# A change to a kernel

A Trainium2 kernel in raw Bass. Each change is traced through the code before it is run; then its result is given, and at the end why.

## The inputs

The reference program's inputs, by name, type and shape:

~~~text
x: float32 [4, 256, 256]
ctx_512: float32 [4, 256, 64]
mask_SxS2_bk1: bool [256, 256]
mask_BxS2_bf0: bool [4, 256]
g_xattn: float32 [2]
g_ffn: float32 [2]
L0_xattn_Wq: float32 [64, 64]
L0_xattn_Wk: float32 [64, 64]
L0_xattn_gamma_raw: float32 []
L0_ffn_gate_up_proj: float32 [4, 256, 512]
L0_ffn_down_proj: float32 [4, 256, 256]
L1_xattn_Wq: float32 [64, 64]
L1_xattn_bq: float32 [64]
L1_xattn_Wk: float32 [64, 64]
L1_xattn_bk: float32 [64]
L1_ffn_gate_w: float32 [256, 64]
L1_ffn_w_gate: float32 [64, 256, 96]
L1_ffn_w_up: float32 [64, 256, 96]
L1_ffn_w_down: float32 [64, 96, 256]
~~~

## The kernel

This version passes the check below. Parts that the changes do not touch are left out, as marked.

~~~python
from contextlib import ExitStack
import concourse.bass as bass
# ... lines 3 to 8 stand in the diff
EPS = 1e-5
TOP_K_RATIO = 0.3
HEADS0 = 4
TOP_K_EXPERTS = 8
MASKED = -1e35
# ... lines 14 to 19 stand in the diff
    C = ctx_in.shape[2]
    NT = B * S // P
    HB = S // P
    NE0, _, GU = gate_up.shape
    I0 = GU // 2
    KC = D // P
    IC = I0 // P
    T = B * S
    NE, _, I1 = w_gate.shape
    HALF = T // 2
    TOPK = max(1, int(S * TOP_K_RATIO))
    ROUNDS = -(-TOPK // 8)
    SIM_SCALE = 1.0 / (float(C // HEADS0) ** 0.5 * HEADS0)
    SCORE_SCALE = float(C) ** -0.5
# ... lines 34 to 40 stand in the diff
        def sem(name):
            return stack.enter_context(nc.semaphore(name))
        ident = sb("ident", [P, P])
        xs = sb("xs", [P, NT, D])
        ctx_rows = sb("ctx_rows", [P, NT, C])
        ctx_t = sb("ctx_t", [C, T])
        w_rows = sb("w_rows", [C, 4, C])
        w_t = sb("w_t", [C, 4, C])
        bias1 = sb("bias1", [C, 2])
        proj_t = sb("proj_t", [C, 4, T])
# ... lines 51 to 53 left out
        adj = sb("adj", [P, NT, S])
# ... lines 55 to 61 left out
        tg = sb("tg", [P, 4])
# ... lines 63 to 71 left out
        base = sb("base", [P, NT, D])
        xn = sb("xn", [P, NT, D])
        xn_t = sb("xn_t", [P, KC, T])
        gu_w = sb("gu_w", [P, NE0, KC, GU])
        down_w = sb("down_w", [P, NE0, IC, D])
        silu0 = sb("silu0", [P, 2, BANK])
        h0_t = sb("h0_t", [P, 2, IC, T // NE0])
        y0_t = sb("y0_t", [P, KC, T])
        row_max = sb("row_max", [P, NT])
        exp_bias = sb("exp_bias", [P, NT])
        row_sum = sb("row_sum", [P, NT])
        inv_sum = sb("inv_sum", [P, NT])
        live = sb("live", [P, NT])
        router = sb("router", [P, KC, NE])
        l_max = sb("l_max", [P, NT, 8])
        l_neg = sb("l_neg", [P, NT])
        e_top = sb("e_top", [P, NT, 8])
# ... lines 89 to 102 stand in the diff
        bank_filled = sem("bank_filled")
        act_evac, dve_evac = sem("act_evac"), sem("dve_evac")
        tanh_ready = sem("tanh_ready")
        coef_ready = sem("coef_ready")
        dve_step = sem("dve_step")
        pen_step, pen_ready = sem("pen_step"), sem("pen_ready")
        topk_ready, sig_ready, adj_ready = sem("topk_ready"), sem("sig_ready"), sem("adj_ready")
        base_ready = sem("base_ready")
        var_ready, eps_added, rstd_ready = sem("var_ready"), sem("eps_added"), sem("rstd_ready")
        ab_ready = sem("ab_ready")
        xn_ready = sem("xn_ready")
# ... lines 114 to 125 stand in the diff
            return len(fills) - 1
        F_CTX = [add_fill("ctx", "act"), add_fill("ctx", "dve")]
        F_W = add_fill("w", "dve")
        F_PROJ = [add_fill("proj", "act" if i % 2 else "dve") for i in range(4 * 2)]
        F_SIM = [add_fill("sim", "act" if i % 2 else "dve") for i in range(B)]
        F_SCORE = [add_fill("score", "act") for i in range(B)]
        F_ADJT = [add_fill("adjt", "dve") for i in range(B)]
        F_XNT = [add_fill("xnt", "act" if i % 2 else "dve") for i in range(B)]
        F_GU = []
        F_DOWN = []
        for e in range(NE0):
            F_GU.append((add_fill("gate", "act"), add_fill("up", "dve")))
            if e:
                F_DOWN.append(add_fill("down", "act"))
        F_DOWN.append(add_fill("down", "act"))
# ... lines 141 to 147 stand in the diff
            eng.wait_ge(act_evac if who == "act" else dve_evac, n)
        def bank(i):
            return psum[:, i % N_BANKS, :]
        def xn_t_view(k, b, permuted):
            if permuted:
                return xn_t[:, k].rearrange("p (e b g) -> p e b g", e=NE0, b=B)[:, :, b, :]
            return xn_t[:, k, b * S:(b + 1) * S]
# ... lines 155 to 160 stand in the diff
            sp.dma_start(ctx_rows[:], ctx_f).then_inc(ld["ctx"], 16)
            for i, w in enumerate((wq0, wk0, wq1, wk1)):
                sp.dma_start(w_rows[:, i, :], w).then_inc(ld["w"], 16)
            sp.dma_start(bias1[:, 0:1], bq1.rearrange("(c a) -> c a", a=1)).then_inc(ld["bias"], 16)
            sp.dma_start(bias1[:, 1:2], bk1.rearrange("(c a) -> c a", a=1)).then_inc(ld["bias"], 16)
            sp.dma_start(xs[:], x_f).then_inc(ld["x"], 16)
            sp.dma_start(gates[:, 0:2], g_xattn.rearrange("(a n) -> a n", a=1).to_broadcast([P, 2])).then_inc(ld["gates"], 16)
            sp.dma_start(gates[:, 2:4], g_ffn.rearrange("(a n) -> a n", a=1).to_broadcast([P, 2])).then_inc(ld["gates"], 16)
            sp.dma_start(gates[:, 4:5], gamma_raw.to_broadcast([P, 1])).then_inc(ld["gates"], 16)
            sp.dma_start(mask_s8[:], mask_ss.rearrange("(h p) m -> p h m", p=P)).then_inc(ld["ms"], 16)
            sp.dma_start(mask_b8[:].rearrange("p b s -> p (b s)"), mask_bs.rearrange("(a b) s -> a (b s)", a=1).to_broadcast([P, B * S])).then_inc(ld["mb"], 16)
            for e in range(NE0):
                sp.dma_start(gu_w[:, e], gate_up[e].rearrange("(k p) n -> p k n", p=P)).then_inc(ld["gu"], 16)
# ... lines 174 to 196 stand in the diff
        def _(pool):
            pool.memset(ident[:], 0.0).then_inc(ident_zero, 1)
            pool.wait_ge(ident_zero, 1)
            pool.affine_select(out=ident[:], in_=ident[:], compare_op=ALU.not_equal, fill=1.0, base=0,
# ... lines 201 to 206 stand in the diff
            pool.tensor_scalar(pen_b[:], mask_b8[:], MASKED, None, ALU.mult).then_inc(pen_step, 1)
            pool.wait_ge(pen_step, 3)
            def inverse_deviation(n):
                pool.wait_ge(var_ready, NT * (n + 1))
                pool.tensor_scalar(var_eps[:, n], mv[:, n, :, 1], EPS, None, ALU.add).then_inc(eps_added, 1)
                pool.wait_ge(eps_added, n + 1)
                pool.tensor_tensor(rstd[:, n], var_eps[:, n], minus_half[:], ALU.pow).then_inc(rstd_ready, 1)
            inverse_deviation(0)
            for b in range(B):
                for h in range(HB):
# ... lines 217 to 222 stand in the diff
                if i >= N_BANKS:
                    emptied(pe, i - N_BANKS)
            pe.wait_ge(ident_ready, 1)
            pe.wait_ge(ld["ctx"], 16)
            for half in range(2):
                i = F_CTX[half]
                begin(i)
                for t in range(NT // 2):
                    last = pe.transpose(bank(i)[0:C, t * P:(t + 1) * P], ctx_rows[:, half * (NT // 2) + t, :], ident[:])
                last.then_inc(bank_filled, 1)
            pe.wait_ge(ld["w"], 64)
            for i in range(4):
                last = pe.transpose(bank(F_W)[0:C, i * C:(i + 1) * C], w_rows[:, i, :], ident[0:C, 0:C])
            last.then_inc(bank_filled, 1)
# ... lines 237 to 239 left out
            for w in range(4):
                for half in range(2):
                    i = F_PROJ[w * 2 + half]
                    begin(i)
                    pe.matmul(bank(i)[0:C, :], w_t[:, w, :], ctx_t[:, half * HALF:(half + 1) * HALF],
                              start=True, stop=True).then_inc(bank_filled, 1)
            for layer, fill in ((0, F_SIM), (1, F_SCORE)):
                for n in range(4):
                    emptied(pe, F_PROJ[layer * 4 + n])
                for b in range(B):
                    i = fill[b]
                    begin(i)
                    for h in range(HB):
                        t = b * HB + h
                        last = pe.matmul(bank(i)[:, h * S:(h + 1) * S], proj_t[:, 2 * layer, t * P:(t + 1) * P],
                                         proj_t[:, 2 * layer + 1, b * S:(b + 1) * S], start=True, stop=True)
                    last.then_inc(bank_filled, 1)
            for b in range(B):
# ... lines 258 to 260 left out
                for h in range(HB):
                    for m in range(HB):
                        last = pe.transpose(bank(i)[:, h * S + m * P:h * S + (m + 1) * P],
                                            adj[:, b * HB + m, h * P:(h + 1) * P], ident[:])
                last.then_inc(bank_filled, 1)
            def transpose_normed(fill, ready):
                for b in range(B):
                    i = fill[b]
                    begin(i)
                    pe.wait_ge(xn_ready, ready + HB * (b + 1))
                    for k in range(KC):
                        for h in range(HB):
                            last = pe.transpose(bank(i)[:, k * S + h * P:k * S + (h + 1) * P],
                                                xn[:, b * HB + h, k * P:(k + 1) * P], ident[:])
                    last.then_inc(bank_filled, 1)
# ... lines 276 to 280 left out
            TE = T // NE0
            def expert_down0(e):
# ... lines 283 to 285 left out
                for hc in range(KC):
                    for ic in range(IC):
                        last = pe.matmul(bank(i)[:, hc * TE:(hc + 1) * TE], down_w[:, e, ic, hc * P:(hc + 1) * P],
                                         h0_t[:, e % 2, ic, :], start=ic == 0, stop=ic == IC - 1)
                last.then_inc(bank_filled, 1)
            for e in range(NE0):
                for part in range(2):
                    i = F_GU[e][part]
                    begin(i)
                    for ic in range(IC):
                        for k in range(KC):
                            c = part * I0 + ic * P
                            last = pe.matmul(bank(i)[:, ic * TE:(ic + 1) * TE], gu_w[:, e, k, c:c + P],
                                             xn_t[:, k, e * TE:(e + 1) * TE], start=k == 0, stop=k == KC - 1)
                    last.then_inc(bank_filled, 1)
# ... lines 301 to 305 left out
            for b in range(B):
                i = F_YT[b]
                begin(i)
                for h in range(HB):
                    for k in range(KC):
                        t = b * HB + h
                        last = pe.transpose(bank(i)[:, h * D + k * P:h * D + (k + 1) * P],
                                            y0_t[:, k, t * P:(t + 1) * P], ident[:])
                last.then_inc(bank_filled, 1)
            transpose_normed(F_XNT2, NT)
            pe.wait_ge(ld["router"], 16)
            for b in range(B):
                i = F_LOGIT[b]
                begin(i)
                for h in range(HB):
                    t = b * HB + h
                    for k in range(KC):
# ... lines 323 to 367 stand in the diff
            act.activation(tg[:], gates[:, 0:4], ACT.Tanh).then_inc(tanh_ready, 1)
            act.activation(gam[:], gates[:, 4:5], ACT.Sigmoid).then_inc(tanh_ready, 1)
            def filled(i):
                act.wait_ge(bank_filled, i + 1)
            filled(F_CTX[0])
            act.copy(ctx_t[:, 0:HALF], bank(F_CTX[0])[0:C, :]).then_inc(act_evac, 1)
            for n in (1, 3, 5, 7):
                w, half = n // 2, n % 2
                i = F_PROJ[n]
                filled(i)
                dst = proj_t[:, w, half * HALF:(half + 1) * HALF]
                if w < 2:
                    act.copy(dst, bank(i)[0:C, :]).then_inc(act_evac, 1)
                else:
                    act.wait_ge(ld["bias"], 32)
                    act.activation(dst, bank(i)[0:C, :], ACT.Identity, bias=bias1[:, w - 2:w - 1]).then_inc(act_evac, 1)
            for b in (1, 3):
                filled(F_SIM[b])
                act.mul(sim[:, b * HB:(b + 1) * HB, :].rearrange("p h s -> p (h s)"), bank(F_SIM[b]), SIM_SCALE).then_inc(act_evac, 1)
            for b in range(B):
                filled(F_SCORE[b])
                act.mul(scores[:, b * HB:(b + 1) * HB, :].rearrange("p h s -> p (h s)"), bank(F_SCORE[b]), SCORE_SCALE).then_inc(act_evac, 1)
            for b in range(B):
                emptied(act, F_SIM[b])
                act.activation(adj[:, b * HB:(b + 1) * HB, :], sim[:, b * HB:(b + 1) * HB, :], ACT.Sigmoid).then_inc(sig_ready, 1)
            act.wait_ge(ab_ready, 1)
            for t in range(NT):
                act.activation(base[:, t], xs[:, t], ACT.Identity, bias=a_shift[:, t:t + 1], scale=a_scale[:, t:t + 1]).then_inc(base_ready, 1)
            def evacuate_xnt(fill, permuted):
                for b in (1, 3):
                    filled(fill[b])
                    for k in range(KC):
                        last = act.copy(xn_t_view(k, b, permuted), xn_bank_view(fill[b], k, permuted))
                    last.then_inc(act_evac, 1)
            evacuate_xnt(F_XNT, True)
            def evacuate_down(e):
                filled(F_DOWN[e])
                for k in range(KC):
                    last = act.copy(y0_t[:, k].rearrange("p (n e) -> p e n", e=NE0)[:, e],
                                    bank(F_DOWN[e])[:, k * (T // NE0):(k + 1) * (T // NE0)])
                last.then_inc(act_evac, 1)
            for e in range(NE0):
# ... lines 410 to 412 left out
                act.activation(silu0[:, e % 2], bank(F_GU[e][0]), ACT.Silu).then_inc(act_evac, 1)
# ... lines 414 to 416 left out
            for t in range(NT):
                act.wait_ge(ebias_ready, t + 1)
                act.activation(work[:, t], work[:, t], ACT.Exp, bias=exp_bias[:, t:t + 1], scale=rstd[:, 2, t:t + 1],
                               accum_out=row_sum[:, t:t + 1]).then_inc(exp_ready, 1)
            evacuate_xnt(F_XNT2, False)
            for b in range(B):
                filled(F_LOGIT[b])
                act.copy(e_rest[:, b * HB:(b + 1) * HB].rearrange("p h n -> p (h n)"), bank(F_LOGIT[b])[:, 0:HB * NE]).then_inc(act_evac, 1)
# ... lines 425 to 438 stand in the diff
            def link(ins):
                steps[0] += 1
                ins.then_inc(dve_step, 1)
                dve.wait_ge(dve_step, steps[0])
            def filled(i):
                dve.wait_ge(bank_filled, i + 1)
            def statistics(n):
                for t in range(NT):
                    last = dve.bn_stats(stats[:, t], xs[:, t])
                link(last)
                for t in range(NT):
                    dve.bn_aggr(mv[:, n, t], stats[:, t]).then_inc(var_ready, 1)
            filled(F_CTX[1])
            dve.tensor_copy(ctx_t[:, HALF:T], bank(F_CTX[1])[0:C, :]).then_inc(dve_evac, 1)
            filled(F_W)
            dve.tensor_copy(w_t[:].rearrange("p w c -> p (w c)"), bank(F_W)[0:C, 0:4 * C]).then_inc(dve_evac, 1)
            for n in (0, 2, 4, 6):
                w, half = n // 2, n % 2
# ... lines 457 to 459 left out
                if w < 2:
                    dve.tensor_copy(dst, bank(i)[0:C, :]).then_inc(dve_evac, 1)
                else:
                    dve.wait_ge(ld["bias"], 32)
                    dve.tensor_scalar(dst, bank(i)[0:C, :], bias1[:, w - 2:w - 1], None, ALU.add).then_inc(dve_evac, 1)
            for b in (0, 2):
                filled(F_SIM[b])
                dve.tensor_scalar(sim[:, b * HB:(b + 1) * HB, :].rearrange("p h s -> p (h s)"), bank(F_SIM[b]), SIM_SCALE, None,
                                  ALU.mult).then_inc(dve_evac, 1)
# ... lines 469 to 478 left out
            dve.tensor_tensor(a_shift[:], a_shift[:], mv[:, 0, :, 0], ALU.mult).then_inc(ab_ready, 1)
            for t in range(NT):
# ... lines 481 to 488 left out
                dve.scalar_tensor_tensor(out=adj[:, t], in0=sim[:, t], scalar=kth, in1=adj[:, t], op0=ALU.is_ge,
                                         op1=ALU.mult).then_inc(adj_ready, 1)
            for b in range(B):
                two = slice(b * HB, (b + 1) * HB)
                filled(F_ADJT[b])
                dve.tensor_tensor(adj[:, two].rearrange("p h s -> p (h s)"), adj[:, two].rearrange("p h s -> p (h s)"),
                                  bank(F_ADJT[b]), ALU.add).then_inc(dve_evac, 1)
                emptied(dve, F_ADJT[b])
                dve.wait_ge(base_ready, HB * (b + 1))
                last = dve.scalar_tensor_tensor(out=xs[:, two], in0=adj[:, two], scalar=coef[:, 1:2], in1=base[:, two],
                                                op0=ALU.mult, op1=ALU.add)
            link(last)
            def normalise(n):
                dve.wait_ge(rstd_ready, n + 1)
                for t in range(NT):
                    dve.tensor_scalar(xn[:, t], xs[:, t], mv[:, n, t, 0:1], rstd[:, n, t:t + 1], ALU.subtract,
                                      ALU.mult).then_inc(xn_ready, 1)
            def evacuate_xnt(fill, permuted):
                for b in (0, 2):
                    filled(fill[b])
                    for k in range(KC):
                        last = dve.tensor_copy(xn_t_view(k, b, permuted), xn_bank_view(fill[b], k, permuted))
                    last.then_inc(dve_evac, 1)
# ... lines 512 to 515 left out
            for e in range(NE0):
                emptied(dve, F_GU[e][0])
                filled(F_GU[e][1])
                if e >= 2:
                    dve.wait_ge(bank_filled, F_DOWN[e - 2] + 1)
                dve.tensor_tensor(h0_t[:, e % 2].rearrange("p i t -> p (i t)"), silu0[:, e % 2], bank(F_GU[e][1]),
                                  ALU.mult).then_inc(dve_evac, 1)
                emptied(dve, F_GU[e][1])
                dve.sem_inc(h0_ready, 1)
            for b in range(B):
                two = slice(b * HB, (b + 1) * HB)
                filled(F_YT[b])
                last = dve.scalar_tensor_tensor(out=xs[:, two].rearrange("p h s -> p (h s)"), in0=bank(F_YT[b]),
                                                scalar=tg[:, 2:3], in1=xs[:, two].rearrange("p h s -> p (h s)"),
                                                op0=ALU.mult, op1=ALU.add).then_inc(dve_evac, 1)
# ... lines 531 to 536 left out
            for t in range(NT):
                link(dve.scalar_tensor_tensor(out=work[:, t], in0=xs[:, t], scalar=mv[:, 2, t, 0:1], in1=scores[:, t],
                                              op0=ALU.subtract, op1=ALU.mult))
                link(dve.tensor_tensor_reduce(out=work[:, t], in0=work[:, t], in1=pen[:, t], scale=1.0, scalar=2 * MASKED,
                                              op0=ALU.add, op1=ALU.max, accum_out=row_max[:, t:t + 1]))
                dve.scalar_tensor_tensor(out=exp_bias[:, t:t + 1], in0=row_max[:, t:t + 1], scalar=-1.0,
                                         in1=rstd[:, 2, t:t + 1], op0=ALU.mult, op1=ALU.mult).then_inc(ebias_ready, 1)
            link(dve.tensor_scalar(live[:], row_max[:], MASKED / 2, None, ALU.is_gt))
            dve.wait_ge(exp_ready, NT)
            link(dve.tensor_tensor(row_sum[:], row_sum[:], live[:], ALU.mult))
            link(dve.reciprocal(inv_sum[:], row_sum[:]))
            link(dve.scalar_tensor_tensor(out=inv_sum[:], in0=inv_sum[:], scalar=tg[:, 1:2], in1=live[:], op0=ALU.mult, op1=ALU.mult))
            for t in range(NT):
# ... lines 550 to 555 stand in the diff
            evacuate_xnt(F_XNT2, False)
            emptied(dve, F_LOGIT[B - 1])
            for t in range(NT):
                last = dve.max(l_max[:, t], e_rest[:, t])
            link(last)
            dve.tensor_scalar(l_neg[:], l_max[:, :, 0], -1.0, None, ALU.mult).then_inc(l_neg_ready, 1)
            for t in range(NT):
# ... lines 563 to 594 stand in the diff
def kernel(**inputs):
    import numpy as _np
    import concourse.bacc as _bacc
    from concourse import mybir as _mybir
    from concourse.bass_utils import run_bass_kernel_spmd as _run
    nc = _bacc.Bacc("TRN2", target_bir_lowering=False, num_devices=1)
    arrays, args = {}, []
    for name in _INS:
# ... lines 603 to 606 left out
        args.append(nc.dram_tensor(f"in_{name}", a.shape, _mybir.dt.from_np(a.dtype), kind="ExternalInput").ap())
# ... lines 608 to 612 left out
~~~

## The check

Each version is built for the chip and then run in the instruction-level simulator with its race detector on. The run must end, and the outputs must be finite and agree with the reference within bounds. A version can fail by a data race, a semaphore race, a deadlock, NaN or inf, wrong values, a read of memory that it has not written, or a refusal by the build. The simulator fills memory that was never written with NaN and refuses most reads of bytes that still belong to an earlier tile.

## Change 1, to the kernel above

~~~diff
--- before.py
+++ after.py
@@ -3,6 +3,9 @@
 from concourse import mybir
 F32 = mybir.dt.float32
 U8 = mybir.dt.uint8
+BF16 = mybir.dt.bfloat16
+I32 = mybir.dt.int32
+U32 = mybir.dt.uint32
 ALU = mybir.AluOpType
 ACT = mybir.ActivationFunctionType
 P = 128
@@ -14,6 +17,9 @@
 REMOVED = -3e38
 N_BANKS = 8
 BANK = 512
+LANES = 4
+PARTS = 3
+N_COLS = 2 + PARTS
 def gated_layers_kernel(nc, x, ctx_in, mask_ss, mask_bs, g_xattn, g_ffn, wq0, wk0, gamma_raw, gate_up, down,
                         wq1, bq1, wk1, bk1, router_w, w_gate, w_up, w_down, out):
     B, S, D = x.shape
@@ -34,7 +40,11 @@
     x_f = x.rearrange("b s d -> (b s) d").rearrange("(t p) d -> p t d", p=P)
     out_f = out.rearrange("b s d -> (b s) d").rearrange("(t p) d -> p t d", p=P)
     ctx_f = ctx_in.rearrange("b s d -> (b s) d").rearrange("(t p) d -> p t d", p=P)
-    rw_dram = nc.dram_tensor("routing_weights_t", [NE, T], F32, kind="Internal").ap()
+    MIN_QUADS = T * TOP_K_EXPERTS // P // LANES
+    MAX_QUADS = P // LANES
+    MAX_COUNT_TILES = T // P
+    xn_dram = nc.dram_tensor("normed_rows", [T + P, D], F32, kind="Internal").ap()
+    sums_dram = [nc.dram_tensor(f"expert_sums{n}", [T + P, D], F32, kind="Internal").ap() for n in range(2)]
     with ExitStack() as stack:
         def sb(name, shape, dt=F32):
             return stack.enter_context(nc.sbuf_tensor(name, shape, dt))
@@ -89,14 +99,41 @@
         e_val = sb("e_val", [P, NT, NE])
         e_rest = sb("e_rest", [P, NT, NE])
         rw = sb("rw", [P, NT, NE])
-        rw_t = sb("rw_t", [NE, T])
-        wg = sb("wg", [P, 2, KC, I1])
-        wu = sb("wu", [P, 2, KC, I1])
-        wd = sb("wd", [I1, 2, D])
-        rwb = sb("rwb", [I1, 2, T])
-        zeros = sb("zeros", [P, BANK])
-        silu1 = sb("silu1", [I1, 2, HALF])
-        h1_t = sb("h1_t", [I1, 2, T])
+        zeros = sb("zeros", [P, 2 * BANK])
+        chosen = sb("chosen", [P, NT, NE], BF16)
+        before = sb("before", [P, P], BF16)
+        ones_b = sb("ones_b", [P, P], BF16)
+        ones_f = sb("ones_f", [P, P])
+        rank = sb("rank", [P, NT, NE])
+        w_rest = sb("w_rest", [P, NT, NE])
+        w_parts = sb("w_parts", [P, NT, NE, PARTS], BF16)
+        n_tiles = sb("n_tiles", [P, NE])
+        n_tiles_i = sb("n_tiles_i", [P, 2, NE], I32)
+        tiles_end = sb("tiles_end", [P, NE])
+        list_scratch = sb("list_scratch", [P, 2, NE])
+        row_id = sb("row_id", [P, 1])
+        empty_row = sb("empty_row", [P, 1])
+        slot_id = sb("slot_id", [P, P], BF16)
+        tile_of = sb("tile_of", [P, 4])
+        tile_diag = sb("tile_diag", [P, 2, P])
+        first_rank = sb("first_rank", [P, P])
+        expert_of = sb("expert_of", [1, P], I32)
+        n_quads = sb("n_quads", [1, 4], I32)
+        local = sb("local", [P, 2, NT])
+        one_hot = sb("one_hot", [P, 2, NT, P], BF16)
+        cols = sb("cols", [P, 2, NT, N_COLS], BF16)
+        slot_cols = sb("slot_cols", [P, LANES, N_COLS])
+        slot_w = sb("slot_w", [P, LANES])
+        gather_at = sb("gather_at", [P, LANES], U32)
+        scatter_at = sb("scatter_at", [P, LANES], U32)
+        x_slots = sb("x_slots", [P, LANES, D])
+        x_slots_t = sb("x_slots_t", [P, 2, KC, P])
+        wg = sb("wg", [P, LANES, KC, I1])
+        wu = sb("wu", [P, LANES, KC, I1])
+        wd = sb("wd", [I1, LANES, D])
+        silu1 = sb("silu1", [I1, 2, P])
+        h1_t = sb("h1_t", [I1, 2, P])
+        y_slots = sb("y_slots", [P, LANES, D])
         psum = stack.enter_context(nc.psum_tensor("psum", [P, N_BANKS, BANK], F32))
         ld = {n: sem("ld_" + n) for n in ("x", "ctx", "w", "bias", "gates", "ms", "mb", "gu", "down", "router")}
         ident_zero, ident_ready = sem("ident_zero"), sem("ident_ready")
@@ -114,12 +151,18 @@
         silu0_ready, h0_ready = sem("silu0_ready"), sem("h0_ready")
         ebias_ready, exp_ready = sem("ebias_ready"), sem("exp_ready")
         l_neg_ready, e_ready, rw_ready = sem("l_neg_ready"), sem("e_ready"), sem("rw_ready")
-        rw_stored, x3_ready = sem("rw_stored"), sem("x3_ready")
-        w_landed = [sem("w_landed0"), sem("w_landed1")]
-        w_used, gu_filled, up_used = sem("w_used"), sem("gu_filled"), sem("up_used")
-        zeros_ready = sem("zeros_ready")
-        silu1_ready, h_ready = sem("silu1_ready"), sem("h_ready")
-        acc_done, out_ready, stored = sem("acc_done"), sem("out_ready"), sem("stored")
+        zeros_ready, consts_ready = sem("zeros_ready"), sem("consts_ready")
+        scratch_zeroed, x3_ready, x3_stored, xn_stored = sem("scratch_zeroed"), sem("x3_ready"), sem("x3_stored"), sem("xn_stored")
+        chosen_ready, diag_ready, lists_ready = sem("chosen_ready"), sem("diag_ready"), sem("lists_ready")
+        cols_ready, list_filled, list_copied, idx_ready = sem("cols_ready"), sem("list_filled"), sem("list_copied"), sem("idx_ready")
+        gathered = [sem(f"gathered{n}") for n in range(LANES)]
+        w_landed = [sem(f"w_landed{n}") for n in range(LANES)]
+        scattered = [sem(f"scattered{n}") for n in range(2)]
+        xt_filled, xt_copied, gu_filled = sem("xt_filled"), sem("xt_copied"), sem("gu_filled")
+        silu1_ready, h_ready, y_filled, y_ready = sem("silu1_ready"), sem("h_ready"), sem("y_filled"), sem("y_ready")
+        local_ready = sem("local_ready")
+        gathers_begun, scatters_begun = sem("gathers_begun"), sem("scatters_begun")
+        sums_loaded, out_ready, stored = sem("sums_loaded"), sem("out_ready"), sem("stored")
         fills = []
         def add_fill(name, engine):
             fills.append((name, engine))
@@ -141,7 +184,9 @@
         F_YT = [add_fill("yt", "dve") for i in range(B)]
         F_XNT2 = [add_fill("xnt2", "act" if i % 2 else "dve") for i in range(B)]
         F_LOGIT = [add_fill("logit", "act") for i in range(B)]
-        F_RWT = [add_fill("rwt", "act" if i % 2 else "dve") for i in range(2)]
+        F_RANK = add_fill("rank", "dve")
+        F_COUNT = add_fill("count", "dve")
+        F_TILES = add_fill("tiles", "dve")
         def emptied(eng, i):
             who = fills[i][1]
             n = sum(1 for f in fills[:i + 1] if f[1] == who)
@@ -155,6 +200,28 @@
         def xn_bank_view(i, k, permuted):
             src = bank(i)[:, k * S:(k + 1) * S]
             return src.rearrange("p (g e) -> p e g", e=NE0) if permuted else src
+        def need(eng, semaphore, n):
+            if not (isinstance(n, int) and n <= 0):
+                eng.wait_ge(semaphore, n)
+        class Tile:
+            def __init__(self, quad, lane):
+                self.quad, self.lane = quad, lane
+                self.j = quad * LANES + lane
+                self.two = lane % 2
+                self.pair = quad * 2 + lane // 2
+            def later(self, n):
+                return Tile(self.quad + (self.lane + n) // LANES, (self.lane + n) % LANES)
+        def over_tiles(eng, slot):
+            eng.wait_ge(lists_ready, 1)
+            inner_quads = eng.value_load(n_quads[0:1, 0:1], min_val=MIN_QUADS - 2, max_val=MAX_QUADS - 2)
+            for lane in range(LANES):
+                slot(Tile(0, lane), None)
+            with eng.Fori(1, inner_quads + 1) as quad:
+                for lane in range(LANES):
+                    slot(Tile(quad, lane), None)
+            for lane in range(LANES):
+                slot(Tile(inner_quads + 1, lane), LANES - 1 - lane)
+            return inner_quads + 1
         block = stack.enter_context(nc.Block())
         @block.sync
         def _(sp):
@@ -174,23 +241,28 @@
             for e in range(NE0):
                 sp.dma_start(down_w[:, e], down[e].rearrange("(k p) n -> p k n", p=P)).then_inc(ld["down"], 16)
             sp.dma_start(router[:], router_w.rearrange("(k p) n -> p k n", p=P)).then_inc(ld["router"], 16)
-            emptied(sp, F_RWT[0])
-            emptied(sp, F_RWT[1])
-            sp.dma_start(rw_dram, rw_t[:]).then_inc(rw_stored, 16)
-            sp.wait_ge(rw_stored, 16)
-            def load(e, k, used):
-                if used is not None:
-                    sp.wait_ge(w_used, used)
-                sp.dma_start(wg[:, k], w_gate[bass.ds(e, 1)].rearrange("a (k p) n -> p (a k) n", p=P)).then_inc(w_landed[k], 16)
-                sp.dma_start(wu[:, k], w_up[bass.ds(e, 1)].rearrange("a (k p) n -> p (a k) n", p=P)).then_inc(w_landed[k], 16)
-                sp.dma_start(wd[:, k], w_down[bass.ds(e, 1)].rearrange("a p n -> p (a n)")).then_inc(w_landed[k], 16)
-                sp.dma_start(rwb[:, k], rw_dram[bass.ds(e, 1), :].to_broadcast([I1, T])).then_inc(w_landed[k], 16)
-            load(0, 0, None)
-            load(1, 1, None)
-            with sp.Fori(1, NE // 2) as i:
-                load(2 * i, 0, 2 * i - 1)
-                load(2 * i + 1, 1, 2 * i)
-            sp.wait_ge(out_ready, NT // 2)
+            sp.wait_ge(zeros_ready, 1)
+            z_rows = zeros[:, 0:2 * BANK].rearrange("p (r d) -> p r d", d=D)
+            for n in range(NT // 4):
+                sp.dma_start(sums_dram[1][n * 4 * P:(n + 1) * 4 * P, :].rearrange("(p r) d -> p r d", p=P), z_rows).then_inc(scratch_zeroed, 16)
+            for rows in (sums_dram[0], sums_dram[1], xn_dram):
+                sp.dma_start(rows[T:T + P, :], zeros[:, 0:D]).then_inc(scratch_zeroed, 16)
+            sp.wait_ge(x3_ready, 1)
+            sp.dma_start(sums_dram[0][0:T, :].rearrange("(t p) d -> p t d", p=P), xs[:]).then_inc(x3_stored, 16)
+            sp.wait_ge(xn_ready, 2 * NT)
+            sp.dma_start(xn_dram[0:T, :].rearrange("(t p) d -> p t d", p=P), xn[:]).then_inc(xn_stored, 16)
+            def load_weights(tile, left):
+                need(sp, y_filled, tile.j - LANES + 1)
+                e = sp.value_load(expert_of[0:1, bass.ds(tile.j, 1)], min_val=0, max_val=NE - 1)
+                n = tile.lane
+                sp.dma_start(wg[:, n], w_gate[bass.ds(e, 1)].rearrange("a (p k) n -> p (a k) n", p=P)).then_inc(w_landed[n], 16)
+                sp.dma_start(wu[:, n], w_up[bass.ds(e, 1)].rearrange("a (p k) n -> p (a k) n", p=P)).then_inc(w_landed[n], 16)
+                sp.dma_start(wd[:, n], w_down[bass.ds(e, 1)].rearrange("a p n -> p (a n)")).then_inc(w_landed[n], 16)
+            last_quad = over_tiles(sp, load_weights)
+            for n in range(2):
+                sp.wait_ge(scattered[n], last_quad * 32 + 32)
+                sp.dma_start((base, adj)[n][:], sums_dram[n][0:T, :].rearrange("(t p) d -> p t d", p=P)).then_inc(sums_loaded, 16)
+            sp.wait_ge(out_ready, 1)
             sp.dma_start(out_f, xs[:]).then_inc(stored, 16)
             sp.wait_ge(stored, 16)
         @block.gpsimd
@@ -201,6 +273,16 @@
                                pattern=[[-1, P]], channel_multiplier=1).then_inc(ident_ready, 1)
             pool.memset(zeros[:], 0.0).then_inc(zeros_ready, 1)
             pool.memset(minus_half[:], -0.5).then_inc(pen_step, 1)
+            pool.memset(ones_b[:], 1.0).then_inc(consts_ready, 1)
+            pool.memset(ones_f[:], 1.0).then_inc(consts_ready, 1)
+            pool.iota(row_id[:], [[0, 1]], base=0, channel_multiplier=1, allow_small_or_imprecise_dtypes=True).then_inc(consts_ready, 1)
+            pool.iota(empty_row[:], [[0, 1]], base=T, channel_multiplier=1, allow_small_or_imprecise_dtypes=True).then_inc(consts_ready, 1)
+            pool.iota(slot_id[:], [[1, P]], base=0, channel_multiplier=0, allow_small_or_imprecise_dtypes=True).then_inc(consts_ready, 1)
+            for n in range(2):
+                pool.iota(cols[:, n, :, 1], [[P, NT]], base=-T, channel_multiplier=0, allow_small_or_imprecise_dtypes=True).then_inc(consts_ready, 1)
+            pool.wait_ge(consts_ready, 7)
+            pool.affine_select(out=before[:], in_=ones_b[:], compare_op=ALU.is_gt, fill=0.0, base=0,
+                               pattern=[[1, P]], channel_multiplier=-1).then_inc(consts_ready, 1)
             pool.wait_ge(ld["ms"], 16)
             pool.tensor_scalar(pen_s[:], mask_s8[:], MASKED, None, ALU.mult).then_inc(pen_step, 1)
             pool.wait_ge(ld["mb"], 16)
@@ -217,6 +299,28 @@
                     pool.tensor_tensor(pen[:, b * HB + h], pen_s[:, h], pen_b[:, b], ALU.add).then_inc(pen_ready, 1)
             for n in range(1, 4):
                 inverse_deviation(n)
+            pool.wait_ge(scratch_zeroed, 16 * (NT // 4 + 3))
+            pool.wait_ge(x3_stored, 16)
+            pool.wait_ge(xn_stored, 16)
+            def gather(tile):
+                need(pool, xt_filled, tile.j - LANES + 1)
+                pool.wait_ge(idx_ready, tile.j + 1)
+                pool.sem_inc(gathers_begun, 1)
+                pool.indirect_dma_start(x_slots[:, tile.lane, :], None, xn_dram,
+                                        bass.IndirectOffsetOnAxis(ap=gather_at[:, tile.lane:tile.lane + 1], axis=0)).then_inc(gathered[tile.lane], 16)
+            def scatter(tile):
+                pool.wait_ge(y_ready, tile.j + 1)
+                need(pool, scattered[tile.two], tile.pair * 16)
+                pool.sem_inc(scatters_begun, 1)
+                pool.indirect_dma_start(sums_dram[tile.two], bass.IndirectOffsetOnAxis(ap=scatter_at[:, tile.lane:tile.lane + 1], axis=0),
+                                        y_slots[:, tile.lane, :], None, compute_op=ALU.add).then_inc(scattered[tile.two], 16)
+            def slot(tile, left):
+                if left is None or left >= 3:
+                    gather(tile.later(3))
+                scatter(tile)
+            for n in range(3):
+                gather(Tile(0, n))
+            over_tiles(pool, slot)
         @block.tensor
         def _(pe):
             def begin(i):
@@ -323,45 +427,63 @@
                         last = pe.matmul(bank(i)[:, h * NE:(h + 1) * NE], xn_t[:, k, t * P:(t + 1) * P], router[:, k, :],
                                          start=k == 0, stop=k == KC - 1)
                 last.then_inc(bank_filled, 1)
-            for half in range(2):
-                i = F_RWT[half]
-                begin(i)
-                pe.wait_ge(rw_ready, (half + 1) * NT // 2)
-                for t in range(NT // 2):
-                    last = pe.transpose(bank(i)[0:NE, t * P:(t + 1) * P], rw[:, half * NT // 2 + t, :], ident[:])
-                last.then_inc(bank_filled, 1)
-            emptied(pe, F_RWT[0])
-            emptied(pe, F_RWT[1])
+            pe.wait_ge(chosen_ready, 1)
+            pe.wait_ge(consts_ready, 8)
+            begin(F_RANK)
+            rank_ps = bank(F_RANK).rearrange("p (t e) -> p t e", t=NT)
+            pe.matmul(rank_ps, before[:], chosen[:], start=True, stop=False)
+            for t in range(NT - 1):
+                last = pe.matmul(rank_ps[:, t + 1:NT, :], ones_b[:], chosen[:, t:t + 1, :].to_broadcast([P, NT - 1 - t, NE]),
+                                 start=False, stop=t == NT - 2)
+            last.then_inc(bank_filled, 1)
+            begin(F_COUNT)
+            for t in range(NT):
+                last = pe.matmul(bank(F_COUNT)[:, 0:NE], ones_b[:], chosen[:, t, :], start=t == 0, stop=t == NT - 1)
+            last.then_inc(bank_filled, 1)
+            begin(F_TILES)
+            pe.wait_ge(diag_ready, 1)
+            pe.matmul(bank(F_TILES)[:, 0:2 * P], ones_f[:], tile_diag[:].rearrange("p n j -> p (n j)"), start=True, stop=True).then_inc(bank_filled, 1)
+            emptied(pe, F_TILES)
             emptied(pe, F_LOGIT[B - 1])
-            pe.wait_ge(zeros_ready, 1)
-            for n in range(4):
-                pe.matmul(psum[:, 4 + n, :], zeros[:, 0:P], zeros[:], start=True, stop=False, skip_group_check=True)
-            def gate_up1(e, k, pair, first=False):
-                pe.wait_ge(w_landed[k], 64 * pair + 64)
-                for half in range(2):
-                    if not first:
-                        pe.wait_ge(up_used, 2 * e + half - 1)
-                    for part, w in enumerate((wg, wu)):
-                        for c in range(KC):
-                            last = pe.matmul(psum[0:I1, 2 * half + part, :], w[:, k, c, :],
-                                             xn_t[:, c, half * HALF:(half + 1) * HALF],
-                                             start=c == 0, stop=c == KC - 1)
-                    last.then_inc(gu_filled, 1)
-            def down1(e, k, signal=None):
-                pe.wait_ge(h_ready, 2 * e + 2)
+            def slot_lists(tile):
+                pe.wait_ge(cols_ready, tile.j + 1)
+                need(pe, list_copied, tile.j - 1)
                 for t in range(NT):
-                    last = pe.matmul(psum[:, 4 + t // 2, (t % 2) * D:(t % 2 + 1) * D], h1_t[:, k, t * P:(t + 1) * P],
-                                     wd[:, k, :], start=False, stop=signal is not None, skip_group_check=True)
-                last.then_inc(signal or w_used, 1)
-            gate_up1(0, 0, 0, first=True)
-            gate_up1(1, 1, 0)
-            down1(0, 0)
-            with pe.Fori(1, NE // 2) as i:
-                gate_up1(2 * i, 0, i)
-                down1(2 * i - 1, 1)
-                gate_up1(2 * i + 1, 1, i)
-                down1(2 * i, 0)
-            down1(NE - 1, 1, acc_done)
+                    last = pe.matmul(psum[:, tile.two, 0:N_COLS], one_hot[:, tile.two, t, :], cols[:, tile.two, t, :],
+                                     start=t == 0, stop=t == NT - 1)
+                last.then_inc(list_filled, 1)
+            def transpose_slots(tile):
+                pe.wait_ge(gathered[tile.lane], tile.quad * 16 + 16)
+                need(pe, xt_copied, tile.j - 1)
+                for k in range(KC):
+                    last = pe.transpose(psum[:, 2 + tile.two, k * P:(k + 1) * P],
+                                        x_slots[:, tile.lane, :].rearrange("p (n k) -> p k n", k=KC)[:, k, :], ident[:])
+                last.then_inc(xt_filled, 1)
+            def gate_up1(tile):
+                pe.wait_ge(xt_copied, tile.j + 1)
+                pe.wait_ge(w_landed[tile.lane], tile.quad * 48 + 48)
+                need(pe, h_ready, tile.j - 1)
+                for part, w in enumerate((wg, wu)):
+                    for k in range(KC):
+                        last = pe.matmul(psum[0:I1, 4 + tile.two, part * P:(part + 1) * P], w[:, tile.lane, k, :],
+                                         x_slots_t[:, tile.two, k, :], start=k == 0, stop=k == KC - 1)
+                last.then_inc(gu_filled, 1)
+            def down1(tile):
+                pe.wait_ge(h_ready, tile.j + 1)
+                need(pe, y_ready, tile.j - 1)
+                pe.matmul(psum[:, 6 + tile.two, 0:D], h1_t[:, tile.two, :], wd[:, tile.lane, :],
+                          start=True, stop=True).then_inc(y_filled, 1)
+            def slot(tile, left):
+                gate_up1(tile)
+                if left is None or left >= 3:
+                    slot_lists(tile.later(3))
+                if left is None or left >= 1:
+                    transpose_slots(tile.later(1))
+                down1(tile)
+            for n in range(3):
+                slot_lists(Tile(0, n))
+            transpose_slots(Tile(0, 0))
+            over_tiles(pe, slot)
         @block.scalar
         def _(act):
             act.wait_ge(ld["gates"], 48)
@@ -425,14 +547,30 @@
             for t in range(NT):
                 act.wait_ge(l_neg_ready, 1)
                 act.activation(e_val[:, t], e_rest[:, t], ACT.Exp, bias=l_neg[:, t:t + 1]).then_inc(e_ready, 1)
-            filled(F_RWT[1])
-            act.copy(rw_t[:, HALF:T], bank(F_RWT[1])[0:NE, :]).then_inc(act_evac, 1)
-            def silu_halves(e):
-                for half in range(2):
-                    act.wait_ge(gu_filled, 2 * e + half + 1)
-                    act.activation(silu1[:, half], psum[0:I1, 2 * half, :], ACT.Silu).then_inc(silu1_ready, 1)
-            with act.Fori(0, NE) as e:
-                silu_halves(e)
+            def copy_lists(tile):
+                need(act, idx_ready, tile.j - LANES + 1)
+                act.wait_ge(list_filled, tile.j + 1)
+                act.copy(slot_cols[:, tile.lane, :], psum[:, tile.two, 0:N_COLS]).then_inc(list_copied, 1)
+            def copy_slots_t(tile):
+                need(act, gu_filled, tile.j - 1)
+                act.wait_ge(xt_filled, tile.j + 1)
+                act.copy(x_slots_t[:, tile.two].rearrange("p k n -> p (k n)"), psum[:, 2 + tile.two, 0:D]).then_inc(xt_copied, 1)
+            def slot(tile, left):
+                act.wait_ge(gu_filled, tile.j + 1)
+                need(act, h_ready, tile.j - 1)
+                act.activation(silu1[:, tile.two], psum[0:I1, 4 + tile.two, 0:P], ACT.Silu).then_inc(silu1_ready, 1)
+                if left is None or left >= 3:
+                    copy_lists(tile.later(3))
+                if left is None or left >= 1:
+                    copy_slots_t(tile.later(1))
+                act.wait_ge(y_filled, tile.j + 1)
+                need(act, scattered[tile.two], (tile.pair - 1) * 16)
+                act.activation(y_slots[:, tile.lane, :], psum[:, 6 + tile.two, 0:D], ACT.Copy,
+                               scale=slot_w[:, tile.lane:tile.lane + 1]).then_inc(y_ready, 1)
+            for n in range(3):
+                copy_lists(Tile(0, n))
+            copy_slots_t(Tile(0, 0))
+            over_tiles(act, slot)
         @block.vector
         def _(dve):
             steps = [0]
@@ -550,6 +688,7 @@
                 last = dve.scalar_tensor_tensor(out=xs[:, t], in0=work[:, t], scalar=inv_sum[:, t:t + 1], in1=xs[:, t],
                                                 op0=ALU.mult, op1=ALU.add)
             link(last)
+            dve.sem_inc(x3_ready, 1)
             statistics(3)
             dve.wait_ge(var_ready, 4 * NT)
             normalise(3)
@@ -563,32 +702,89 @@
                 dve.wait_ge(e_ready, t + 1)
                 link(dve.max(e_top[:, t], e_val[:, t]))
                 link(dve.match_replace(e_rest[:, t], e_top[:, t], e_val[:, t], -1.0))
+                dve.tensor_scalar(chosen[:, t], e_rest[:, t], 0.0, None, ALU.is_lt)
                 link(dve.scalar_tensor_tensor(out=e_rest[:, t], in0=e_rest[:, t], scalar=0.0, in1=e_val[:, t], op0=ALU.is_lt,
                                               op1=ALU.mult, accum_out=l_neg[:, t:t + 1]))
                 link(dve.reciprocal(l_max[:, t, 0:1], l_neg[:, t:t + 1]))
-                dve.tensor_scalar(rw[:, t], e_rest[:, t], l_max[:, t, 0:1], None, ALU.mult).then_inc(rw_ready, 1)
-            filled(F_RWT[0])
-            dve.tensor_copy(rw_t[:, 0:HALF], bank(F_RWT[0])[0:NE, :]).then_inc(dve_evac, 1)
-            def weigh(e, k, pair, first):
-                dve.wait_ge(w_landed[k], 64 * pair + 64)
-                if not first:
-                    dve.wait_ge(w_used, e - 1)
-                for half in range(2):
-                    dve.wait_ge(silu1_ready, 2 * e + half + 1)
-                    cols = slice(half * HALF, (half + 1) * HALF)
-                    dve.tensor_tensor(h1_t[:, k, cols], silu1[:, half], psum[0:I1, 2 * half + 1, :], ALU.mult).then_inc(up_used, 1)
-                    dve.wait_ge(up_used, 2 * e + half + 1)
-                    dve.tensor_tensor(h1_t[:, k, cols], h1_t[:, k, cols], rwb[:, k, cols], ALU.mult).then_inc(h_ready, 1)
-            weigh(0, 0, 0, True)
-            weigh(1, 1, 0, True)
-            with dve.Fori(1, NE // 2) as i:
-                weigh(2 * i, 0, i, False)
-                weigh(2 * i + 1, 1, i, False)
-            dve.wait_ge(acc_done, 1)
-            for n in range(NT // 2):
-                two = xs[:, 2 * n:2 * n + 2].rearrange("p h s -> p (h s)")
-                dve.scalar_tensor_tensor(out=two, in0=psum[:, 4 + n, :], scalar=tg[:, 3:4], in1=two, op0=ALU.mult,
-                                         op1=ALU.add).then_inc(out_ready, 1)
+                link(dve.tensor_scalar(rw[:, t], e_rest[:, t], l_max[:, t, 0:1], tg[:, 3:4], ALU.mult, ALU.mult))
+            dve.sem_inc(chosen_ready, 1)
+            link(dve.tensor_copy(w_parts[:, :, :, 0], rw[:]))
+            link(dve.tensor_tensor(w_rest[:], rw[:], w_parts[:, :, :, 0], ALU.subtract))
+            link(dve.tensor_copy(w_parts[:, :, :, 1], w_rest[:]))
+            link(dve.tensor_tensor(w_rest[:], w_rest[:], w_parts[:, :, :, 1], ALU.subtract))
+            link(dve.tensor_copy(w_parts[:, :, :, 2], w_rest[:]))
+            filled(F_RANK)
+            link(dve.scalar_tensor_tensor(out=rank[:].rearrange("p t e -> p (t e)"), in0=bank(F_RANK), scalar=1.0,
+                                          in1=chosen[:].rearrange("p t e -> p (t e)"), op0=ALU.add, op1=ALU.mult))
+            dve.tensor_scalar(rank[:], rank[:], -1.0, None, ALU.add).then_inc(dve_evac, 1)
+            filled(F_COUNT)
+            dve.tensor_scalar(n_tiles_i[:, 0], bank(F_COUNT)[:, 0:NE], float(P - 1), None, ALU.add).then_inc(dve_evac, 1)
+            emptied(dve, F_COUNT)
+            link(dve.tensor_scalar(n_tiles_i[:, 1], n_tiles_i[:, 0], 7, None, ALU.arith_shift_right))
+            link(dve.tensor_copy(n_tiles[:], n_tiles_i[:, 1]))
+            link(dve.memset(list_scratch[:], 0.0))
+            link(dve.tensor_tensor_scan(tiles_end[:], n_tiles[:], list_scratch[:, 0], 0.0, ALU.add, ALU.add))
+            dve.wait_ge(consts_ready, 8)
+            link(dve.tensor_scalar(list_scratch[:, 0], tiles_end[:], row_id[:], 0.0, ALU.is_le, ALU.add, accum_out=tile_of[:, 0:1]))
+            link(dve.scalar_tensor_tensor(out=list_scratch[:, 1], in0=tiles_end[:], scalar=row_id[:], in1=n_tiles[:],
+                                          op0=ALU.is_le, op1=ALU.mult, accum_out=tile_of[:, 1:2]))
+            link(dve.tensor_tensor(tile_of[:, 1:2], row_id[:], tile_of[:, 1:2], ALU.subtract))
+            link(dve.tensor_scalar(tile_of[:, 2:3], tile_of[:, 0:1], float(NE), float(MAX_COUNT_TILES), ALU.is_ge, ALU.mult))
+            link(dve.tensor_tensor(tile_of[:, 1:2], tile_of[:, 1:2], tile_of[:, 2:3], ALU.add))
+            link(dve.tensor_scalar(tile_of[:, 0:1], tile_of[:, 0:1], float(NE - 1), None, ALU.min))
+            link(dve.tensor_scalar(tile_of[:, 1:2], tile_of[:, 1:2], float(P), None, ALU.mult))
+            for n in range(2):
+                last = dve.tensor_scalar(tile_diag[:, n], ident[:], tile_of[:, n:n + 1], None, ALU.mult)
+            last.then_inc(diag_ready, 1)
+            link(dve.tensor_scalar(n_tiles_i[0:1, 0, 0:1], tiles_end[0:1, NE - 1:NE], float(LANES - 1), None, ALU.add))
+            link(dve.tensor_scalar(n_tiles_i[0:1, 1, 0:1], n_tiles_i[0:1, 0, 0:1], 2, None, ALU.arith_shift_right))
+            link(dve.tensor_scalar(n_quads[0:1, 0:1], n_tiles_i[0:1, 1, 0:1], 2.0, None, ALU.subtract))
+            filled(F_TILES)
+            dve.tensor_copy(first_rank[:], bank(F_TILES)[:, P:2 * P])
+            dve.tensor_copy(expert_of[:], bank(F_TILES)[0:1, 0:P]).then_inc(dve_evac, 1)
+            emptied(dve, F_TILES)
+            dve.sem_inc(lists_ready, 1)
+            def prepare(tile):
+                need(dve, list_filled, tile.j - 1)
+                two = tile.two
+                e = dve.value_load(expert_of[0:1, bass.ds(tile.j, 1)], min_val=0, max_val=NE - 1)
+                dve.tensor_tensor(local[:, two], rank[:, :, bass.ds(e, 1)].rearrange("p t a -> p (t a)"),
+                                  first_rank[:, bass.ds(tile.j, 1)].to_broadcast([P, NT]), ALU.subtract).then_inc(local_ready, 1)
+                dve.wait_ge(local_ready, tile.j + 1)
+                dve.tensor_scalar(cols[:, two, :, 0], local[:, two], -1.0, row_id[:], ALU.mult, ALU.add)
+                dve.tensor_copy(cols[:, two, :, 2:N_COLS], w_parts[:, :, bass.ds(e, 1), :].rearrange("p t a n -> p t (a n)"))
+                for t in range(NT):
+                    last = dve.tensor_scalar(one_hot[:, two, t, :], slot_id[:], local[:, two, t:t + 1], None, ALU.is_equal)
+                last.then_inc(cols_ready, 1)
+            def slot_rows(tile):
+                n = tile.lane
+                dve.wait_ge(list_copied, tile.j + 1)
+                need(dve, y_ready, tile.j - LANES + 1)
+                need(dve, gathered[n], tile.quad * 16)
+                dve.scalar_tensor_tensor(out=slot_w[:, n:n + 1], in0=slot_cols[:, n, 2:3], scalar=slot_cols[:, n, 3:4],
+                                         in1=slot_cols[:, n, 4:5], op0=ALU.add, op1=ALU.add)
+                dve.scalar_tensor_tensor(out=gather_at[:, n:n + 1], in0=slot_cols[:, n, 0:1], scalar=empty_row[:],
+                                         in1=slot_cols[:, n, 1:2], op0=ALU.add, op1=ALU.add).then_inc(idx_ready, 1)
+            def slot(tile, left):
+                n = tile.lane
+                need(dve, scattered[tile.two], (tile.pair - 1) * 16)
+                dve.tensor_copy(scatter_at[:, n:n + 1], gather_at[:, n:n + 1])
+                dve.wait_ge(silu1_ready, tile.j + 1)
+                need(dve, y_filled, tile.j - 1)
+                dve.tensor_tensor(h1_t[:, tile.two], silu1[:, tile.two], psum[0:I1, 4 + tile.two, P:2 * P], ALU.mult).then_inc(h_ready, 1)
+                if left is None or left >= 3:
+                    slot_rows(tile.later(3))
+                if left is None:
+                    prepare(tile.later(4))
+            prepare(Tile(0, 0))
+            prepare(Tile(0, 1))
+            for n in range(3):
+                slot_rows(Tile(0, n))
+                if n < 2:
+                    prepare(Tile(0, n + 2))
+            over_tiles(dve, slot)
+            dve.wait_ge(sums_loaded, 32)
+            dve.tensor_tensor(xs[:], base[:], adj[:], ALU.add).then_inc(out_ready, 1)
 _INS = ["x", "ctx_512", "mask_SxS2_bk1", "mask_BxS2_bf0", "g_xattn", "g_ffn", "L0_xattn_Wq", "L0_xattn_Wk",
         "L0_xattn_gamma_raw", "L0_ffn_gate_up_proj", "L0_ffn_down_proj", "L1_xattn_Wq", "L1_xattn_bq", "L1_xattn_Wk",
         "L1_xattn_bk", "L1_ffn_gate_w", "L1_ffn_w_gate", "L1_ffn_w_up", "L1_ffn_w_down"]
~~~

### Trace

1. Hunks, in order.
 - Dtypes BF16, I32, U32; constants LANES=4, PARTS=3, N_COLS=5.
 - DRAM: `rw_dram` goes; `xn_dram` and two `sums_dram`, each [T+P, D], come.
 - SBUF: dense buffers (`rw_t`, `rwb`) go; rank, list, slot and four-lane weight buffers come; `zeros` doubles.
 - Semaphores replaced. F_RWT is replaced by F_RANK, F_COUNT, F_TILES, all "dve".
 - Helpers `need`, `Tile`, `over_tiles`.
 - sync: zeroes and stores scratch, loads weights per tile, reloads sums into `base` and `adj`.
 - gpsimd: constants, gathers, accumulating scatters.
 - tensor: rank/count/tiles matmuls, then banks 0-1 lists, 2-3 transposes, 4-5 gate/up, 6-7 down.
 - scalar: list copies, transposed copies, Silu, weighted output.
 - vector: x3 signal, `chosen`, list building, `prepare`, `slot_rows`, `slot`, final add.

2. Sizes. `xs = adj*coef + base` forces S=D; `rank_ps` splits one 512-column bank into NT x NE. With B=4, S=256: T=1024, NT=8, KC=2, NE=64. There are 8192 (token, expert) pairs, so tiles number at least 64 and at most 127. Quads are 16 to 32, and `n_quads` holds 14 to 30, inside `MIN_QUADS - 2` and `MAX_QUADS - 2`. The SBUF total cannot be formed, as lines 51 to 71 are partly left out.

3. Constants. `consts_ready` gets two memsets, three iotas and two `cols` iotas, 7, then `before` makes 8. `pen_step` still reaches 3. `before[k,m]` is 1 where m-k > 0, so `before.T @ chosen` counts earlier rows in the same 128; `ones_b` matmuls add earlier row tiles. `chosen` is written without a wait, but a later `link` on the in-order vector queue precedes `dve.sem_inc(chosen_ready, 1)`.

4. Does the F_RANK accumulation lose bits? The first matmul has `start=True` over all 512 columns, clearing the bank's bits and setting them everywhere. The seven others add on `t+1:NT`. The Trainium skill's PSUM page makes this an add per element. One oddity: columns of t=0 see only `stop=False`, and `skip_group_check=True`, used in the removed seeding, is absent. The bank gets one start and one final stop before it is read, and the skill says `last_mm` has no effect on hardware. How the group check treats sub-regions is not shown, so this stays a residual risk.

5. Rank and lists. `(count+1)*chosen - 1` gives -1 for unchosen pairs. `n_tiles = (count+127)>>7`; the scan gives inclusive ends. Partition j then counts ends <= j (expert) and subtracts the tiles before it. Tiles past the end get +8, thus first rank >= 1024, above any rank 1023; the expert is clamped to 63. Diagonal times ones broadcasts both rows. Each in-place step is linked, except the one on `rank`, which `emptied(dve, F_COUNT)` covers; `emptied(dve, F_TILES)` precedes `lists_ready`. Fill counts agree: three dve fills, three `dve_evac` increments.

6. Slot columns. A match has local = slot s. Column 0 sums to p-s, within ±127 and exact in bf16; column 1 is 128t-1024, also exact. Then `gather_at` = (p-s)+(1024+s)+(128t-1024) = 128t+p. An empty slot gives 1024+s, at most 1151 of 1152 rows. Three bf16 parts rebuild the fp32 weight. Each scatter's indices are distinct, which the skill's DMA page requires of accumulate-add.

7. DRAM contents. Two zero DMAs of 512 rows plus three pads give 80 = `16 * (NT // 4 + 3)`. `xs` is stored after `x3_ready`, `xn` after 16. gpsimd waits for all three before gathering. Same-parity scatters are serial through `need(pool, scattered[tile.two], tile.pair * 16)`; the two parities use different tensors. No read-modify-write overlaps another.

8. Prologue. vector: prepare 0, 1; slot_rows 0; prepare 2 (`list_filled`>=1); slot_rows 1; prepare 3 (>=2); slot_rows 2 (`list_copied`>=3). tensor: slot_lists(2) needs `cols_ready`>=3 and `list_copied`>=1, both available. Gather 0 needs `idx_ready`>=1. No cycle.

9. Middle trip, j=20 (quad 5, lane 0, pair 10). tensor gate_up needs `xt_copied`>=21, `w_landed[0]`>=288 = 6*48, `h_ready`>=19. slot_lists(23) needs prepare(23), done at the end of vector slot 19. transpose(21) needs `gathered[1]`>=96; gather(21) was issued in pool slot 18, whose slot_rows(21) needs `y_ready`>=18, tile 17. down1 needs `h_ready`>=21. Each wait points to earlier work, so the pipe moves.

10. Reuse. Lane buffers: weights wait `y_filled`>=17 (tile 16); `x_slots` waits on the transpose of j-4; `slot_w` on `y_ready`; `gather_at` on `gathered`; `y_slots` and `scatter_at` on `scattered`>=144, nine scatters, tile 16 being index 8. Pair buffers: `one_hot` and `cols` on `list_filled` of j-2, `x_slots_t` on `gu_filled`, `h1_t` on `y_filled`, `silu1` on `h_ready`. Every PSUM refill waits for its reader, so PE never writes a bank during its evacuation. In banks 4-5 the second `start` clears bits, not the finished gate data.

11. Does `scatter_at` read `gather_at` on vector with no wait on `idx_ready`? The skill's vector page says a same-engine read-after-write needs one. For tile j the write is in slot(j-3). In slot(j-1), `silu1_ready`>=j implies PE's gate_up(j-1), which follows down1(j-2) and its `h_ready`>=j-1. That increment is from slot(j-2), later on the same in-order queue than the write. This covers the last quad also: N+3 is written in slot N, confirmed through h of N+1. For j=0 and 1, slot_rows(2) and slot_rows(3) wait on lists whose `cols_ready` came from prepare(2) and prepare(3), after the writes. Closed.

12. Last trips. Lane 0 of the last quad (left=3) handles lists, rows and gather for N+3; lanes 0-2 transpose the next; `prepare` stops at the preceding quad, which made N..N+3. sync waits `last_quad * 32 + 32`, two scatters of 16 per parity per quad. Then `sums_loaded` 32 and the final add; `xs` was read long before through `x3_stored`.

13. Semaphores and operands. A wait on 16q of `gathered` or `scattered` cannot be met by a later DMA, since that one is issued only after the earlier one completes or after the wait's own consequence. `w_landed` waits for all three loads. Vector instructions here take at most one PSUM tensor; gpsimd takes none; accumulating DMAs are on gpsimd, as the skill requires. Weight rows `(p k)` match `"p (n k) -> p k n"`.

14. Weighing. No printed line gives a certain fault. The riskiest new access is the `scatter_at` copy of `gather_at`, closed by `pe.wait_ge(h_ready, tile.j + 1)` in down1 and the following `silu1_ready` wait. The remaining doubt is the group check's treatment of F_RANK's sub-region accumulation and the unseen space. The forecast is a pass.

Verdict before the run: it passes the check (chance of passing: 70 in 100).

### Result

The version passed the check.

## Why change 1 passed

A near version failed with a data race:

~~~text
RaceCondition: Single-core race (core 0)
READ(local) without proper synchronization with prior op WRITE(local) which is DVE instruction #580, but this READ is only synchronized with DVE instructions through #575.
Prior Instruction I-2697 : DVE TensorTensor out=[dt.float32@local_set:[[16, 128], [1, 8]]] in=[dt.float32@rank_set:R[DVE_tmp_2700][[512, 128], [64, 8]], dt.float32@first_rank_set:R[DVE_tmp_2702][[128, 128], [0, 8]]] op=AluOpType.subtract  update:S[dve_step]++1
[cut]
~~~

From that version to this one:

~~~diff
--- before.py
+++ after.py
@@ -161,4 +161,5 @@
         xt_filled, xt_copied, gu_filled = sem("xt_filled"), sem("xt_copied"), sem("gu_filled")
         silu1_ready, h_ready, y_filled, y_ready = sem("silu1_ready"), sem("h_ready"), sem("y_filled"), sem("y_ready")
+        local_ready = sem("local_ready")
         gathers_begun, scatters_begun = sem("gathers_begun"), sem("scatters_begun")
         sums_loaded, out_ready, stored = sem("sums_loaded"), sem("out_ready"), sem("stored")
@@ -748,6 +749,7 @@
                 two = tile.two
                 e = dve.value_load(expert_of[0:1, bass.ds(tile.j, 1)], min_val=0, max_val=NE - 1)
-                link(dve.tensor_tensor(local[:, two], rank[:, :, bass.ds(e, 1)].rearrange("p t a -> p (t a)"),
-                                       first_rank[:, bass.ds(tile.j, 1)].to_broadcast([P, NT]), ALU.subtract))
+                dve.tensor_tensor(local[:, two], rank[:, :, bass.ds(e, 1)].rearrange("p t a -> p (t a)"),
+                                  first_rank[:, bass.ds(tile.j, 1)].to_broadcast([P, NT]), ALU.subtract).then_inc(local_ready, 1)
+                dve.wait_ge(local_ready, tile.j + 1)
                 dve.tensor_scalar(cols[:, two, :, 0], local[:, two], -1.0, row_id[:], ALU.mult, ALU.add)
                 dve.tensor_copy(cols[:, two, :, 2:N_COLS], w_parts[:, :, bass.ds(e, 1), :].rearrange("p t a n -> p t (a n)"))
~~~

The easiest place to break is the read of `local` in `prepare`, right after its write on the same vector queue. The Trainium skill's vector page says a same-engine read-after-write is not made safe by queue order and needs a semaphore.

The near version used `link`, whose `steps[0]` is a Python counter. It advances while the code is traced, but the `Fori` body in `over_tiles` is traced once. The wait inside the loop therefore carries a fixed number. On the first trip that number fits; from the second trip on, `dve_step` has already reached it, and the wait passes before the new write is done.

The message fits: the write to `local` carries `update:S[dve_step]++1`, is DVE instruction #580, and the read is ordered only through #575. The reader is cut from the message; likely it is the next line, `dve.tensor_scalar(cols[:, two, :, 0], local[:, two], ...)`.

The passing version increments `local_ready` once per `prepare` and waits with `dve.wait_ge(local_ready, tile.j + 1)`. Tiles are prepared in order 0, 1, 2, ..., and `tile.j` follows the loop register, so each trip waits for its own write. Reuse of `local` two tiles later is covered by `need(dve, list_filled, tile.j - 1)`. The message confirms the unordered read on one queue; that the count is frozen is read from `link` and the `Fori` body, since the message names neither the trip nor the number waited for.

The trace in hindsight. The checks of the looped waits in steps 9 to 11 carried the forecast, and step 11 closed another vector read-after-write, `scatter_at` from `gather_at`, with the right chain of waits. The trace never examined `local_ready`: step 10 names `one_hot` and `cols`, but no step asks whether the read of `local` waits on a value that moves with the loop. That is the place the near version broke. Two doubts were left open, the group check's view of the F_RANK sub-regions (step 4) and the SBUF total that rested on left-out lines (step 2); the pass settles both for the build and simulator only. Nothing was run on a chip.

To carry over. When a same-engine wait is placed inside a runtime loop, on a semaphore that is not reset or lowered each trip, check that its target is computed from the loop register; a count kept in Python is frozen at tracing and orders the dependency on the first trip only.
